# A change to a kernel

A Trainium2 kernel in Tile. Each change is traced through the code before it is run; then its result is given, and at the end why.

## The inputs

From the reference program:

~~~python
kernel_name = 'mk_sandwich_d2_jaxref_r8_d8c273'
~~~

The reference program's inputs, by name, type and shape:

~~~text
L0_attn_x: float32 [4, 1024, 128]
L0_attn_time_decay: float32 [128]
L0_attn_time_first: float32 [128]
L0_attn_time_shift: float32 [1, 1, 128]
L0_attn_Wk: float32 [128, 128]
L0_attn_Wv: float32 [128, 128]
L0_attn_Wr: float32 [128, 128]
L0_attn_Wck: float32 [512, 128]
L0_attn_Wcv: float32 [128, 512]
L0_attn_Wcr: float32 [128, 128]
L0_attn_ln1_w: float32 [128]
L0_attn_ln1_b: float32 [128]
L0_attn_ln2_w: float32 [128]
L0_attn_ln2_b: float32 [128]
L0_ffn_w_gate: float32 [16, 128]
L0_ffn_w1_e: float32 [16, 64, 128]
L0_ffn_w3_e: float32 [16, 64, 128]
L0_ffn_w2_e: float32 [16, 128, 64]
L0_ffn_w1_s: float32 [128, 128]
L0_ffn_w3_s: float32 [128, 128]
L0_ffn_w2_s: float32 [128, 128]
L1_attn_Wq: float32 [128, 128]
L1_attn_Wk: float32 [128, 128]
L1_attn_Wv: float32 [128, 128]
L1_attn_Wbeta: float32 [128, 32]
L1_attn_bbeta: float32 [32]
L1_attn_Wo: float32 [128, 128]
L1_attn_bo: float32 [128]
L1_attn_ln_gamma: float32 [128]
L1_attn_ln_beta: float32 [128]
L1_ffn_attn_norm_w: float32 [128]
L1_ffn_ffn_norm_w: float32 [128]
L1_ffn_wq: float32 [128, 128]
L1_ffn_wk: float32 [32, 128]
L1_ffn_wv: float32 [32, 128]
L1_ffn_wo: float32 [128, 128]
L1_ffn_gate_w: float32 [8, 128]
L1_ffn_expert_w: float32 [8, 128, 128]
~~~

## The kernel

This version passes the check below. Parts that the changes do not touch are left out, as marked.

~~~python
from collections import deque
from contextlib import ExitStack
import numpy as np
import concourse.bass as bass
import concourse.tile as tile
from concourse import mybir
from concourse.masks import make_causal_mask, make_identity
from concourse._compat import with_exitstack
FP = mybir.dt.float32
BF = mybir.dt.bfloat16
AF = mybir.ActivationFunctionType
ALU = mybir.AluOpType
AX = mybir.AxisListType
PSUM = bass.MemoryType.PSUM
P = 128
NB = 4
T = 1024
CH = 512
NH = T // CH
NBLK = T // P
MASKED = -1.0e30
VECS = [
    "time_first", "time_shift", "ln1_w", "ln1_b", "ln2_w", "ln2_b", "bo", "ln_gamma",
    "ln_beta", "attn_norm_w", "ffn_norm_w", "bbeta0", "bbeta1",
]
VI = {n: i for i, n in enumerate(VECS)}
def r3(ap, a):
    return ap.rearrange("p (a b) -> p a b", a=a)
@with_exitstack
def sandwich(ctx: ExitStack, tc: tile.TileContext, x, vecs, cmats, rope, wa, wb, wc, wd, out):
    nc = tc.nc
    const = ctx.enter_context(tc.tile_pool(name="const", bufs=1))
    dram = ctx.enter_context(tc.tile_pool(name="dram", bufs=2, space=bass.MemoryType.DRAM))
    for_a, for_b = ExitStack(), ExitStack()
    pa = for_a.enter_context(tc.tile_pool(name="pa", bufs=1, side="left"))
    pb = for_b.enter_context(tc.tile_pool(name="pb", bufs=1, side="right"))
    nc.scalar.preload_act_table_set("natural_log_exp_and_others")
    cm = const.tile([P, 3 * P + 64], FP, name="cm")
    nc.sync.dma_start(out=cm, in_=cmats)
    center, mean, selden = (cm[:, i * P : (i + 1) * P] for i in range(3))
    into = r3(cm[:, 3 * P :], 2)
    vt = const.tile([P, len(VECS)], FP, name="vt")
    nc.sync.dma_start(out=vt, in_=vecs)
    def vec(name):
        i = VI[name]
        return vt[:, i : i + 1]
    xT = [const.tile([P, T], FP, name=f"xT{b}") for b in range(NB)]
    means = const.tile([P, NB, NBLK], FP, name="means")
    xtok = {}
    def load_x(b, h):
        xt = pa.tile([P, 4, P], FP, tag="xtok", name="xtok", bufs=2)
        nc.sync.dma_start(out=xt, in_=x[b, h * CH : (h + 1) * CH, :].rearrange("(n p) c -> p n c", p=P))
        xtok[b, h] = xt
    load_x(0, 0)
    wat = pa.tile([P, 12, P], FP, name="wat", bufs=1)
    nc.sync.dma_start(out=wat, in_=wa.rearrange("p (a b) -> p a b", a=12))
    load_x(0, 1)
    wbt = pb.tile([P, 3 * 1024 + 3 * 128 + 16], FP, name="wbt")
    nc.sync.dma_start(out=wbt, in_=wb)
    wct = const.tile([P, 4 * P + 32], FP, name="wct", bufs=1)
    nc.sync.dma_start(out=wct, in_=wc)
    ident = const.tile([P, P], FP, name="ident")
    make_identity(nc, ident)
    def filled(val, name):
        t = const.tile([P, 1], FP, name=name)
        nc.gpsimd.memset(t, val)
        return t
    one = filled(1.0, "one")
    eps5 = filled(1e-5, "eps5")
    eps6 = filled(1e-6, "eps6")
    eps10 = filled(1e-10, "eps10")
    eps11 = filled(1e-11, "eps11")
    class Room:
        def __init__(self, pool, stage, bufs, sbuf=None, own=""):
            self.pool, self.stage, self.bufs, self.sbuf, self.own = pool, stage, bufs, sbuf, own
        def __call__(self, shape, name, dt=FP):
            return self.pool.tile(shape, dt, tag="mm" + self.stage, name=name, bufs=self.bufs)
        def scratch(self, tag, shape=(P, CH), bufs=2):
            return self.sbuf.tile(list(shape), FP, tag=tag + self.own, name=tag, bufs=bufs)
    def chunk(h):
        return slice(h * CH, (h + 1) * CH)
    def rstd(var, eps, scale=1.0, to=None):
        r = var if to is None else to
        nc.scalar.activation(r, var, AF.Ln, bias=eps, scale=scale)
        nc.scalar.activation(r, r, AF.Exp, scale=-0.5)
        return r
    def mean_square(pp, src, bias=0.0):
        sq = pp.scratch("rs")
        nc.scalar.activation(sq, src, AF.Square, bias=bias)
        return project(pp, mean, sq, "ln_v")
    def sigmoid(dst, src, plus=0.0):
        nc.vector.tensor_scalar(dst, src, plus, -41.0, ALU.add, ALU.max)
        nc.scalar.activation(dst, dst, AF.Exp, scale=-1.0)
        nc.scalar.activation(dst, dst, AF.Ln, bias=one)
        nc.scalar.activation(dst, dst, AF.Exp, scale=-1.0)
    def project(pp, lhsT, rhs, name):
        ps = pp([P, CH], name)
        nc.tensor.matmul(ps, lhsT=lhsT, rhs=rhs, start=True, stop=True)
        return ps
    def topk(vals, nb, n_e, k, restart, pool):
        v8 = pool.tile([P, nb, 8], FP, name="v8")
        for n in range(nb):
            nc.vector.max(out=v8[:, n, :], in_=vals[:, n, :])
        shape = [P, nb, n_e]
        thr = v8[:, :, k - 1 : k].to_broadcast(shape)
        sel = pool.tile(shape, FP, name="sel")
        nc.vector.tensor_tensor(sel, vals, thr, op=ALU.is_gt)
        eq = pool.tile(shape, FP, name="eq")
        nc.vector.tensor_tensor(eq, vals, thr, op=ALU.is_equal)
        left = pool.tile([P, nb, 1], FP, name="left")
        nc.vector.tensor_reduce(left, sel, AX.X, ALU.add)
        nc.vector.tensor_scalar(left, left, -1.0, float(k), ALU.mult, ALU.add)
        nth = pool.tile(shape, FP, name="nth")
        flat = "p n e -> p (n e)"
        nc.vector.tensor_tensor_scan(
            nth.rearrange(flat), restart.rearrange(flat), eq.rearrange(flat), 0.0,
            op0=ALU.mult, op1=ALU.add,
        )
        nc.vector.tensor_tensor(nth, nth, left.to_broadcast(shape), op=ALU.is_le)
        nc.vector.tensor_mul(eq, eq, nth)
        nc.vector.tensor_add(sel, sel, eq)
        return sel
    def restarts(nb, n_e, pool, name):
        t = pool.tile([P, nb, n_e], FP, name=name, bufs=1)
        nc.gpsimd.memset(t, 1.0)
        nc.gpsimd.memset(t[:, :, 0:1], 0.0)
        return t
    def normalized(w, nb, n_e, plus, pool):
        s = pool.tile([P, nb, 1], FP, name="wsum")
        nc.vector.tensor_reduce(s, w, AX.X, ALU.add)
        if plus:
            nc.vector.tensor_scalar_add(s, s, plus)
        nc.vector.reciprocal(s, s)
        nc.vector.tensor_mul(w, w, s.to_broadcast([P, nb, n_e]))
    nfirst = const.tile([P, 1], FP, name="nfirst")
    nc.gpsimd.tensor_scalar_mul(nfirst, vec("time_first"), -1.0)
    def stage_a(b, pp):
        own = pp.own
        ts = vec("time_shift")
        def buf(tag, shape=(P, CH), bufs=1):
            return pa.tile(list(shape), FP, tag=tag + own, name=tag, bufs=bufs)
        x1 = buf("x1", (P, T))
        h2 = buf("h2", (P, T + 1))
        carry = buf("carry", (P, 4), 2)
        nc.gpsimd.tensor_copy(carry[:, 0:1], ts)
        nc.gpsimd.memset(carry[:, 1:2], 0.0)
        nc.gpsimd.memset(carry[:, 2:3], 1.0)
        nc.gpsimd.memset(carry[:, 3:4], 0.0)
        def chained(tag, which):
            t = buf(tag, (P, CH + 1))
            nc.gpsimd.tensor_copy(t[:, 0:1], carry[:, which : which + 1])
            return t
        def keep(t, which, h):
            if h + 1 < NH:
                nc.gpsimd.tensor_copy(carry[:, which : which + 1], t[:, CH : CH + 1])
        def sigmoid_steps(dst, src, plus=0.0):
            nc.vector.tensor_scalar(dst, src, plus, -41.0, ALU.add, ALU.max)
            yield
            nc.scalar.activation(dst, dst, AF.Exp, scale=-1.0)
            nc.scalar.activation(dst, dst, AF.Ln, bias=one)
            nc.scalar.activation(dst, dst, AF.Exp, scale=-1.0)
            yield
        for h in range(NH):
            c = chunk(h)
            if (b, h) not in xtok:
                load_x(b, h)
            xt = xtok[b, h]
            at = means[:, b, h * 4 : h * 4 + 4]
            nc.vector.tensor_reduce(at, xt, AX.X, ALU.add)
            nc.vector.tensor_scalar_mul(at, at, 1.0 / P)
            nc.gpsimd.tensor_sub(xt, xt, at.unsqueeze(2).to_broadcast([P, 4, P]))
            yield
            pt = pp([P, CH], "x_t")
            for j in range(4):
                nc.tensor.transpose(pt[:, j * P : (j + 1) * P], xt[:, j, :], ident)
            nc.scalar.copy(xT[b][:, c], pt)
            yield
            var = mean_square(pp, xT[b][:, c])
            yield
            rs = rstd(var, eps5, to=pp.scratch("rs"))
            both = rstd(var, eps10, scale=1.0 + 1e-5)
            yield
            nc.gpsimd.tensor_mul(x1[:, c], xT[b][:, c], rs)
            hs = chained("hs", 0)
            nc.vector.scalar_tensor_tensor(
                hs[:, 1:], xT[b][:, c], vec("ln1_w"), both, op0=ALU.mult, op1=ALU.mult
            )
            nc.vector.tensor_scalar_add(hs[:, 1:], hs[:, 1:], vec("ln1_b"))
            keep(hs, 0, h)
            yield
            xxx = buf("xxx")
            nc.gpsimd.tensor_sub(xxx, hs[:, 1:], hs[:, :CH])
            nc.vector.scalar_tensor_tensor(xxx, xxx, ts, hs[:, 1:], op0=ALU.mult, op1=ALU.add)
            yield
            k, v, r = buf("k"), buf("v"), buf("r")
            nc.scalar.copy(k, project(pp, wat[:, 0, :], xxx, "k_ps"))
            nc.vector.tensor_copy(v, project(pp, wat[:, 1, :], xxx, "v_ps"))
            yield
            later_r = sigmoid_steps(r, project(pp, wat[:, 2, :], xxx, "r_ps"))
            mx = chained("mx", 1)
            nc.vector.tensor_tensor_scan(mx[:, 1:], k, k, mx[:, 0:1], op0=ALU.max, op1=ALU.max)
            keep(mx, 1, h)
            yield
            next(later_r)
            d = buf("d")
            nc.gpsimd.tensor_sub(d, mx[:, :CH], mx[:, 1:])
            nc.scalar.activation(d, d, AF.Exp)
            ss = chained("ss", 2)
            nc.gpsimd.tensor_sub(ss[:, 1:], k, mx[:, 1:])
            nc.scalar.activation(ss[:, 1:], ss[:, 1:], AF.Exp)
            yield
            nc.vector.tensor_tensor_scan(ss[:, 1:], d, ss[:, 1:], ss[:, 0:1], op0=ALU.mult, op1=ALU.add)
            keep(ss, 2, h)
            yield from later_r
            nc.scalar.activation(d, ss[:, :CH], AF.Ln)
            yield
            nc.vector.tensor_add(d, d, mx[:, :CH])
            nc.vector.tensor_sub(d, d, k)
            yield
            e1, e2 = mx[:, :CH], k
            nc.vector.tensor_scalar_min(e1, d, 0.0)
            nc.scalar.activation(e1, e1, AF.Exp)
            nc.vector.tensor_scalar_max(e2, d, 0.0)
            nc.scalar.activation(e2, e2, AF.Exp, scale=-1.0)
            yield
            nc.vector.tensor_mul(e2, e2, v)
            aa = chained("aa", 3)
            nc.vector.tensor_tensor_scan(aa[:, 1:], e1, e2, aa[:, 0:1], op0=ALU.mult, op1=ALU.add)
            keep(aa, 3, h)
            yield
            yield from sigmoid_steps(d, d, nfirst)
            o = xxx
            nc.gpsimd.tensor_sub(o, aa[:, :CH], v)
            nc.vector.tensor_mul(o, o, d)
            yield
            nc.gpsimd.tensor_add(o, o, v)
            nc.vector.tensor_mul(o, o, r)
            yield
            nc.gpsimd.tensor_add(x1[:, c], x1[:, c], o)
            yield
            pc_ = project(pp, center, x1[:, c], "ln_c")
            var = mean_square(pp, pc_)
            yield
            rs = rstd(var, eps5, to=pp.scratch("rs"))
            yield
            now = h2[:, 1 + h * CH : 1 + (h + 1) * CH]
            nc.vector.scalar_tensor_tensor(now, pc_, vec("ln2_w"), rs, op0=ALU.mult, op1=ALU.mult)
            nc.vector.tensor_scalar_add(now, now, vec("ln2_b"))
            yield
        nc.gpsimd.tensor_copy(h2[:, 0:1], h2[:, T : T + 1])
        for h in range(NH):
            c = chunk(h)
            now = h2[:, 1 + h * CH : 1 + (h + 1) * CH]
            xx2 = buf("xxx")
            nc.gpsimd.tensor_sub(xx2, h2[:, c], now)
            nc.vector.scalar_tensor_tensor(xx2, xx2, ts, now, op0=ALU.mult, op1=ALU.add)
            yield
            rc = buf("r")
            later_r = sigmoid_steps(rc, project(pp, wat[:, 11, :], xx2, "rc_ps"))
            next(later_r)
            kcs = []
            for j in range(4):
                kc = pa.tile([P, CH], FP, tag="kc", name="kc", bufs=4)
                nc.scalar.activation(kc, project(pp, wat[:, 3 + j, :], xx2, "kc_ps"), AF.Relu)
                nc.scalar.activation(kc, kc, AF.Square)
                kcs.append(kc)
            pv = pp([P, CH], "vv_ps")
            for j in range(4):
                nc.tensor.matmul(pv, lhsT=wat[:, 7 + j, :], rhs=kcs[j], start=(j == 0), stop=(j == 3))
            yield
            yield from later_r
            nc.vector.tensor_mul(rc, pv, rc)
            nc.gpsimd.tensor_add(rc, rc, x1[:, c])
            yield
            pc_ = project(pp, center, rc, "ln_c")
            var = mean_square(pp, pc_)
            yield
            rs = rstd(var, eps5, to=pp.scratch("rs"))
            yield
            nc.vector.tensor_mul(rc, pc_, rs)
            nc.gpsimd.tensor_add(xT[b][:, c], xT[b][:, c], rc)
            yield
    tri = pb.tile([P, 4, 4], FP, name="tri")
# ... lines 284 to 292 left out
    def centered(w3d, n, pool, name):
        m = pool.tile([P, n, 1], FP, name=name, bufs=1)
        nc.vector.tensor_reduce(m, w3d, AX.X, ALU.add)
        nc.vector.tensor_scalar_mul(m, m, 1.0 / P)
        nc.gpsimd.tensor_sub(w3d, w3d, m.to_broadcast([P, n, P]))
    centered(w2, 8, pb, "w2mean")
    centered(w2s.unsqueeze(1), 1, pb, "w2smean")
    ready_b = {}
    def gates_b(b, pp):
        n1 = []
        ready_b[b] = n1, dram.tile([16, 8, T], FP, tag="rows", name="rows")
        for h in range(NH):
            var = mean_square(pp, xT[b][:, chunk(h)])
            yield
            rs = rstd(var, eps5)
            n1.append(pb.tile([P, CH], FP, tag="n1", name="n1", bufs=3))
            nc.vector.tensor_mul(n1[h], xT[b][:, chunk(h)], rs)
            yield
        pg = pp([P, NBLK, 16], "gate_ps")
        for n in range(NBLK):
            nc.tensor.matmul(
                pg[:, n, :], lhsT=n1[n // 4][:, n % 4 * P : (n % 4 + 1) * P], rhs=wgate, start=True, stop=True
            )
        yield
        s = pb.tile([P, NBLK, 16], FP, name="s")
        nc.vector.tensor_scalar_max(s, pg, -87.0)
        nc.scalar.activation(s, s, AF.Exp, scale=-1.0)
        nc.vector.tensor_scalar_add(s, s, 1.0)
        nc.vector.reciprocal(s, s)
        pairs = s.rearrange("p n (a b) -> p (n a) b", b=2)
        hi = pb.tile([P, NBLK * 4, 2], FP, name="hi")
        lo = pb.tile([P, NBLK * 4, 2], FP, name="lo")
# ... lines 325 to 327 left out
        best = pb.tile([P, NBLK * 4], FP, name="best")
        nc.vector.tensor_max(best, hi[:, :, 0], hi[:, :, 1])
        second = pb.tile([P, NBLK * 4], FP, name="second")
        nc.vector.tensor_tensor(second, hi[:, :, 0], hi[:, :, 1], op=ALU.min)
        other = pb.tile([P, NBLK * 4], FP, name="other")
        nc.vector.tensor_max(other, lo[:, :, 0], lo[:, :, 1])
        nc.vector.tensor_max(second, second, other)
        nc.vector.tensor_add(best, best, second)
        shape = [P, NBLK, 4, 4]
        mine = r3(best, NBLK).unsqueeze(3).to_broadcast(shape)
        theirs = r3(best, NBLK).unsqueeze(2).to_broadcast(shape)
        gt = pb.tile(shape, FP, name="gt")
        nc.vector.tensor_tensor(gt, theirs, mine, op=ALU.is_gt)
        ge = pb.tile(shape, FP, name="ge")
        nc.vector.tensor_tensor(ge, theirs, mine, op=ALU.is_equal)
        nc.vector.tensor_mul(ge, ge, tri.unsqueeze(1).to_broadcast(shape))
        nc.vector.tensor_add(gt, gt, ge)
        allowed = pb.tile([P, NBLK, 4], FP, name="allowed")
        nc.vector.tensor_reduce(allowed, gt, AX.X, ALU.add)
        nc.vector.tensor_single_scalar(allowed, allowed, 2.0, op=ALU.is_lt)
        masked = pb.tile([P, NBLK, 16], FP, name="masked")
# ... lines 349 to 355 left out
        for h in range(NH):
# ... lines 357 to 359 left out
            comb = pb.tile([16, CH], FP, tag="comb", name="comb")
# ... lines 361 to 365 left out
    def stage_b(b, pp):
        n1, rows = ready_b.pop(b)
        pairs_of = rows.rearrange("(c e) k t -> c (e k) t", e=2)
        for h in range(NH):
# ... lines 370 to 372 left out
            def add_up(last):
                w, a = hid.pop(0)
                nc.tensor.matmul(py, lhsT=w, rhs=a, start=(w is w2s), stop=last)
            for j in [8, 0, 1, 2, 3, 4, 5, 6, 7]:
# ... lines 377 to 379 left out
                a = pb.tile([P, CH], FP, tag="hid", name="hid", bufs=4)
                nc.vector.tensor_scalar_max(a, pgate, -41.0)
                g = pb.tile([P, CH], FP, tag="g", name="g", bufs=2)
# ... lines 383 to 386 left out
                if not shared:
                    gate = pb.tile([P, CH], FP, tag="gate", name="gate", bufs=3)
# ... lines 389 to 404 left out
    wrot = const.tile([P, 2, P], FP, name="wrot", bufs=1)
    for i in range(2):
        src = wqk[i].rearrange("p (h a d) -> p h a d", a=2, d=4)
        dst = wrot[:, i, :].rearrange("p (h a d) -> p h a d", a=2, d=4)
        nc.gpsimd.tensor_copy(dst[:, :, 0, :], src[:, :, 1, :])
        nc.gpsimd.tensor_copy(dst[:, :, 1, :], src[:, :, 0, :])
    wbrep = const.tile([P, 2, P], FP, name="wbrep", bufs=1)
# ... lines 412 to 417 left out
    gcenter = const.tile([P, P], FP, name="gcenter", bufs=1)
    nc.vector.tensor_scalar_mul(gcenter, center, vec("ln_gamma"))
    less = const.tile([P, 2], FP, name="less", bufs=1)
    with tc.tile_pool(name="pp0", bufs=1, space=PSUM) as pp0:
        for i, name in enumerate(("bo", "ln_beta")):
            ps = pp0.tile([P, 1], FP, name="less_ps", bufs=1)
# ... lines 424 to 427 left out
    LAG = 8
    def wait_for_it():
        for _ in range(LAG):
            yield
    def mean_square_steps(pp, src):
        sq = pp.scratch("rs")
        nc.scalar.activation(sq, src, AF.Square)
        yield
        yield
        ps = project(pp, mean, sq, "ln_v")
        yield
        return ps
    def stage_c(b, pp, banks=None):
        own = {"n": 0}
        def state(i):
            if banks is None:
                return pc.tile([P, CH], FP, tag=f"st{i}", name=f"st{i}")
            tags = ["qs", "st0", "qs", "st1", "qs", "beta0", "qs", "st0", "qs", "st1", "beta1", "phi0"]
            tag = tags[own["n"] % len(tags)]
            own["n"] += 1
            return pc.tile([P, CH], FP, tag=tag, name=f"st{i}", bufs={"qs": 5, "st0": 2, "st1": 2}.get(tag, 1))
        behind_c = pc.tile([P, 2, 9], FP, tag="behind_c", name="behind_c")
        for h in range(NH):
            c = chunk(h)
            n2 = pc.tile([P, CH], FP, tag="n2", name="n2", bufs=1)
            if banks is None:
                phi = [pc.tile([P, CH], FP, tag=f"phi{i}", name=f"phi{i}", bufs=1) for i in range(2)]
                beta = [pc.tile([P, CH], FP, tag=f"beta{i}", name=f"beta{i}", bufs=1) for i in range(2)]
            else:
                phi = [
                    banks.tile([P, CH], FP, tag="q", name="q_phi"),
                    pc.tile([P, CH], FP, tag="phi1", name="phi1", bufs=1),
                ]
                beta = [banks.tile([P, CH], FP, tag=f"beta{i}", name=f"beta{i}_ps") for i in range(2)]
            turn = pc.tile([P, 2, CH], FP, tag="turn", name="turn", bufs=1)
# ... lines 463 to 470 left out
            v = pc.tile([P, CH], FP, tag="o", name="v")
            nc.scalar.copy(v, pv)
            yield
            rows = dram.tile([P, CH], FP, tag="v", name="v_rows")
            nc.sync.dma_start(out=rows, in_=v)
            by_e = rows.rearrange("(h e) t -> e h t", e=8)
            for i in range(2):
                straight = project(pp, wqk[i], n2, "qk_ps")
                yield
                u = pc.tile([P, CH], FP, tag="u", name="u", bufs=1)
                w = pc.tile([P, CH], FP, tag="w", name="w", bufs=1)
# ... lines 482 to 507 left out
            def fetch(e):
                values[e] = pc.tile([P, CH], FP, tag="vrep", name="vrep", bufs=3)
                nc.sync.dma_start(out=values[e], in_=by_e[e].unsqueeze(1).to_broadcast([16, 8, CH]))
            def keyed(e):
                kvs[e] = pc.tile([P, CH], FP, tag="kv", name="kv")
                nc.gpsimd.tensor_mul(kvs[e], values.pop(e), k)
            def scan(e, i):
                if i == 0:
                    sts[e] = [state(m) for m in range(2)]
                before = behind_c[:, i, e : e + 1]
                nc.vector.tensor_tensor_scan(
                    sts[e][i], beta[i], kvs[e], before if h else 0.0, op0=ALU.mult, op1=ALU.add,
                )
            def add(e):
                s0, s1 = sts.pop(e)
                if h + 1 < NH:
                    for i, st in enumerate((s0, s1)):
                        nc.scalar.copy(behind_c[:, i, e : e + 1], st[:, CH - 1 : CH])
                if banks is None:
                    sums_e[e] = [pc.tile([P, CH], FP, tag="qs", name="qs", bufs=5)]
                    nc.gpsimd.tensor_add(sums_e[e][0], s0, s1)
                else:
                    sums_e[e] = [s0, s1]
            def times_q(e):
                for s_ in sums_e[e]:
                    nc.vector.tensor_mul(s_, s_, q)
# ... lines 534 to 536 left out
            for n, e in enumerate(order + [None, None, None]):
# ... lines 538 to 545 left out
                yield
                if 1 <= n <= len(order):
                    add(order[n - 1])
                yield
                if 2 <= n <= len(order) + 1:
                    times_q(order[n - 2])
                yield
                if n == 3:
                    den = pp([P, CH], "den_ps")
                    parts = sums_e.pop(8)
                    for m, s_ in enumerate(parts):
                        nc.tensor.matmul(den, lhsT=selden, rhs=s_, start=(m == 0), stop=(m == len(parts) - 1))
                    yield
                    qz = pc.tile([P, CH], FP, tag="qz", name="qz", bufs=1)
                    nc.scalar.activation(qz, den, AF.Ln, bias=eps6)
                    nc.scalar.activation(qz, qz, AF.Exp, scale=-1.0)
                if n in ((7, 11) if banks is None else (6, 10)):
                    part = n // 8
                    pn = pp([P, CH], "num_ps")
                    four = [sums_e.pop(4 * part + e4) for e4 in range(4)]
                    for m in range(len(four[0])):
                        for e4 in range(4):
                            nc.tensor.matmul(
                                pn[32 * e4 : 32 * e4 + 32, :], lhsT=into[:, part, :], rhs=four[e4][m],
                                start=(m == 0), stop=(m == len(four[0]) - 1),
                            )
                    yield
                    o = pc.tile([P, CH], FP, tag="o", name="o")
                    nc.vector.tensor_mul(o, pn, qz)
                    os.append(o)
            yield
            po = pp([P, CH], "o_ps")
            for i in range(2):
                nc.tensor.matmul(po, lhsT=wo_c, rhs=os[i], start=(i == 0), stop=(i == 1))
            yield
            hh = pc.tile([P, CH], FP, tag="u", name="hh", bufs=1)
            nc.vector.scalar_tensor_tensor(hh, po, bo_c, n2, op0=ALU.add, op1=ALU.add)
            yield
            var = yield from mean_square_steps(pp, hh)
            rs = rstd(var, eps5)
            yield
            nc.vector.tensor_mul(hh, hh, rs)
            yield
            yield
            pg = project(pp, gcenter, hh, "g_ps")
            yield
            ho = pc.tile([P, CH], FP, tag="w", name="ho", bufs=1)
            nc.scalar.activation(ho, pg, AF.Identity, bias=beta_c)
            yield
            var = yield from mean_square_steps(pp, ho)
            rs = rstd(var, eps5)
            yield
            nc.vector.tensor_mul(ho, ho, rs)
            yield
            yield
            nc.gpsimd.tensor_add(xT[b][:, c], xT[b][:, c], ho)
            yield
    def whole(steps):
        for _ in steps:
            pass
    pp_c = ctx.enter_context(tc.tile_pool(name="pp1c", bufs=1, space=PSUM))
    banks_b, banks_a, banks_q = ExitStack(), ExitStack(), ExitStack()
    pp_b = banks_b.enter_context(tc.tile_pool(name="pp1b", bufs=1, space=PSUM))
    pp_a = banks_a.enter_context(tc.tile_pool(name="pp1a", bufs=1, space=PSUM))
    SIDE, BEHIND = 3, 12
    rooms_a = [Room(pp_a, "a", 3, pa, f"_{i}") for i in range(SIDE)]
    room_b = Room(pp_b, "b", 3, pb)
    running, waiting = [], list(range(NB))
    count = 0
    while running or waiting:
        if waiting and (len(running) == 0 or (len(running) < SIDE and count >= BEHIND)):
            b = waiting.pop(0)
            running.append(stage_a(b, rooms_a[b % SIDE]))
            count = 0
        running = [g for g in running if not next(g, True)]
        count += 1
    banks_a.close()
    for_a.close()
    pc = ctx.enter_context(tc.tile_pool(name="pc", bufs=2, side="left", reuse_waits="tile"))
    room_c = Room(pp_c, "c", 2, pc)
    def experts_b(b):
        ahead = gates_b(b + 1, room_b) if b + 1 < NB else iter(())
        for n, _ in enumerate(stage_b(b, room_b)):
            if n in (3, 5) or 10 < n < 18:
                next(ahead, None)
        whole(ahead)
    pp_q = banks_q.enter_context(tc.tile_pool(name="pp1q", bufs=1, space=PSUM, reuse_waits="tile"))
# ... lines 633 to 635 left out
    pk = ctx.enter_context(tc.tile_pool(name="pk", bufs=1, side="left", reuse_waits="tile"))
    pe = ctx.enter_context(tc.tile_pool(name="pe", bufs=2, side="left", reuse_waits="tile"))
    room_f = room_c
    wdt = pk.tile([P, 128 + 32 + 32 + 128 + 8], FP, name="wdt")
    nc.sync.dma_start(out=wdt, in_=wd[:, 0:328])
    identb = pk.tile([P, P], BF, name="identb")
    nc.gpsimd.tensor_copy(identb, ident)
    later = pk.tile([P, 4, P], BF, name="later")
    m = pe.tile([P, P], FP, tag="a", name="m", bufs=1)
# ... lines 645 to 649 left out
    QSCALE = float(1.0 / np.sqrt(8).astype(np.float32))
    KROWS, ROWS = 72, 75
    keys_r = [pk.tile([P, NH, 4, CH], BF, name=f"keys_r{i}") for i in range(2)]
    for kr in keys_r:
        nc.gpsimd.memset(kr[64:128], -1.0)
    def parts3(dst, src):
        nc.gpsimd.tensor_sub(src, src, dst[:, 0])
        nc.gpsimd.tensor_copy(dst[:, 1], src)
        nc.gpsimd.tensor_sub(dst[:, 2], src, dst[:, 1])
    n3s, qrs, vas, drams, sums, pavs = {}, {}, {}, {}, {}, {}
    held = deque()
    behind_it = deque()
    moving = deque()
    now, due = [0], []
    def later_on(ticks, fn):
        due.append((now[0] + ticks, fn))
    def heads(b, h):
        c = chunk(h)
        if h == 0:
            vas[b] = pe.tile([P, NBLK, 4, 32], FP, tag="va", name="va")
            nc.gpsimd.memset(vas[b], 0.0)
            nc.gpsimd.memset(vas[b][:, :, :, 8:9], 1.0)
            drams[b] = (
                dram.tile([NH, 3, P, CH], BF, tag="dq", name="dq"),
                dram.tile([NH, 3, 32, CH], BF, tag="dk", name="dk"),
            )
        dq, dk = drams[b]
        n3 = n3s[b, h] = pe.tile([P, CH], FP, tag="n3", name="n3", bufs=4)
        a = pe.tile([P, CH], FP, tag="a", name="a", bufs=1)
        var = yield from mean_square_steps(room_f, xT[b][:, c])
        rs = rstd(var, eps5, to=room_f.scratch("rs"))
        both = rstd(var, eps11, scale=1.0 + 1e-6)
        yield
        nc.gpsimd.tensor_mul(n3, xT[b][:, c], rs)
        nc.vector.scalar_tensor_tensor(a, xT[b][:, c], vec("attn_norm_w"), both, op0=ALU.mult, op1=ALU.mult)
        yield
        yield
        for w, n, scale, to, name in (
            (wdt[:, 128:160], 32, 1.0, dk, "k"), (wdt[:, 0:128], P, QSCALE, dq, "q"),
        ):
# ... lines 690 to 692 left out
            whole_ = pe.tile([n, CH], FP, tag="whole", name=name + "w", bufs=1)
            part = pe.tile([n, 3, CH], BF, tag="part", name=name + "p", bufs=2)
# ... lines 695 to 702 left out
        pv = room_f([P, 4, 32], "v_ps")
# ... lines 704 to 709 left out
    def spread(b, h):
        dq, dk = drams[b]
        kr = keys_r[b % 2]
        qr = qrs[b, h] = pe.tile([P, 16, CH], BF, tag="qr", name="qr")
# ... lines 714 to 725 left out
    def maxima(b, i):
# ... lines 727 to 731 left out
        ms = pe.tile([P, 2, 16], FP, tag="ms", name="ms", bufs=3)
# ... lines 733 to 746 left out
        def early(h):
            sc = to_max([P, CH], "sm")
            nc.tensor.matmul(sc, lhsT=qr[0:KROWS, h, tb], rhs=kr[0:KROWS, 0, h // 4, :], start=True, stop=True)
            nc.vector.tensor_reduce(ms[:, 1, h : h + 1], sc, AX.X, ALU.max)
        def rows():
            mp = pe.tile([P, 3, 16], BF, tag="mp", name="mp", bufs=3)
            left = pe.tile([P, 16], FP, tag="ml", name="ml", bufs=3)
# ... lines 754 to 760 left out
            def turned():
                pm = to_max([48, P], "m_ps", BF)
                nc.tensor.transpose(pm, mp.rearrange("p i h -> p (i h)"), identb)
                def kept():
                    mt = pe.tile([48, P], BF, tag="mt", name="mt", bufs=3)
                    nc.vector.tensor_copy(mt, pm)
                    def placed():
                        for k in range(3):
                            nc.sync.dma_start(
                                out=qr[KROWS + k : KROWS + k + 1, :, tb], in_=mt[16 * k : 16 * k + 16, :]
                            )
                        placed_rows.add((b, i))
                    later_on(3, placed)
# ... lines 774 to 779 left out
    def weighted(b, i):
        qr, kr, va = qrs[b, i // 4], keys_r[b % 2], vas[b]
        tb = slice(i % 4 * P, (i % 4 + 1) * P)
        def products():
            for _ in range(4):
                j, g, pr = held.popleft()[1:]
                if (j, g) == (0, 0):
                    pavs[b, i] = pp([P, CH], "av")
                nc.tensor.matmul(
                    pavs[b, i][32 * g : 32 * g + 32, :], lhsT=va[:, j, g, :], rhs=pr, start=(j == 0), stop=(j == i),
                )
            if j == i:
                later_on(1, finish)
        def unit(j, g):
# ... lines 794 to 798 left out
            pr = pd.tile([P, CH], FP, tag="pr", name="pr", bufs=10)
# ... lines 800 to 809 left out
        def finish():
            av = pd.tile([P, CH], FP, tag="avs", name="av_sb")
            nc.scalar.copy(av, pavs.pop((b, i)))
            if i % 4 == 0:
                sums[b, i // 4] = dram.tile([4, 4, 9, CH], FP, tag="sums", name="sums")
            to = sums[b, i // 4].rearrange("g r d t -> g d r t")
            def stored():
                for g in range(4):
                    nc.sync.dma_start(out=to[g][:, :, tb], in_=r3(av[32 * g : 32 * g + 9, :], 4))
                if i % 4 == 3:
                    behind_it.append(experts(b, i // 4))
            later_on(4, stored)
        return [lambda j=j, g=g: unit(j, g) for j in range(i + 1) for g in range(4)]
    def project_out(b, h):
        n3, of = n3s[b, h], sums.pop((b, h))
        num = pd.tile([P, CH], FP, tag="share", name="num", bufs=3)
        den = pd.tile([P, CH], FP, tag="every", name="den", bufs=4)
        heads_of = of.rearrange("g r d t -> (g r) d t")
        nc.sync.dma_start(out=den, in_=heads_of[:, 8:9].to_broadcast([16, 8, CH]))
        nc.sync.dma_start(out=num, in_=heads_of[:, 0:8])
        yield from wait_for_it()
        nc.scalar.activation(den, den, AF.Ln)
        nc.scalar.activation(den, den, AF.Exp, scale=-1.0)
# ... lines 833 to 842 left out
    def experts(b, h):
        yield from wait_for_it()
        yield from project_out(b, h)
        c = chunk(h)
        hT = n3s[b, h]
        n4 = pd.tile([P, CH], FP, tag="n4", name="n4", bufs=1)
        var = yield from mean_square_steps(room_f, hT)
        rs = rstd(var, eps6)
# ... lines 851 to 858 left out
        lg = pd.tile([P, 4, 8], FP, name="lg")
# ... lines 860 to 862 left out
        top = pd.tile([P, 4, 1], FP, name="top")
# ... lines 864 to 874 left out
        pt = room_f([8, CH], "comb_ps")
# ... lines 876 to 878 left out
        comb = pd.tile([8, CH], FP, tag="last", name="comb", bufs=1)
# ... lines 880 to 882 left out
        row = dram.tile([8, CH], FP, tag="row", name="row")
# ... lines 884 to 886 left out
        def spread_gate():
            every = pd.tile([P, CH], FP, tag="every", name="every", bufs=4)
            nc.sync.dma_start(out=every, in_=row[len(gates)].partition_broadcast(P))
            gates.append(every)
        for e in range(4):
            spread_gate()
        yield from wait_for_it()
        y = room_f([P, CH], "y")
        nc.tensor.matmul(y, lhsT=center, rhs=hT, start=True, stop=False)
        shares = []
        def weigh():
            shares.append(pd.tile([P, CH], FP, tag="share", name="share", bufs=3))
            nc.gpsimd.tensor_mul(shares[-1], n4, gates[len(shares) - 1])
# ... lines 900 to 913 left out
        var = yield from mean_square_steps(room_f, n4)
        rs = rstd(var, eps5)
# ... lines 916 to 925 left out
        last = pd.tile([P, 4, P], FP, tag="last", name="last", bufs=1)
        nc.vector.tensor_add(last, px, means[:, b, h * 4 : h * 4 + 4].unsqueeze(2).to_broadcast([P, 4, P]))
        for _ in range(4):
# ... lines 929 to 933 left out
    AHEAD = 2
# ... lines 935 to 944 left out
        done = 0
# ... lines 946 to 953 left out
    def front():
        for b in range(1, NB):
            if b >= 2:
                yield from stage_c(b, room_f)
            for h in range(NH):
                yield from heads(b, h)
                ready.add((b, h))
    coming = front()
    PER_TICK, PER_TICK_BEHIND = 0.5, 0.65
    owed = [0.0, 0.0]
    def advance():
        if next(coming, True):
            owed[0] = -1.0e9
    def tick():
        now[0] += 1
        while due and min(due, key=lambda d: d[0])[0] <= now[0]:
# ... lines 970 to 992 left out
    pd = ctx.enter_context(tc.tile_pool(name="pd", bufs=2, side="right", reuse_waits="tile"))
    pm, ps, pav = (
        ctx.enter_context(tc.tile_pool(name="pp2" + n, bufs=1, space=PSUM, reuse_waits="tile")) for n in "msd"
    )
    to_max, scores, pp = Room(pm, "m", 3), Room(ps, "s", 2), Room(pav, "d", 1)
    wexp = pd.tile([P, 8, P], FP, name="wexp", bufs=1)
# ... lines 999 to 1053 left out
    def rows(w):
        return w.reshape(-1, P, w.shape[1]).transpose(1, 0, 2).reshape(P, -1)
# ... lines 1056 to 1063 left out
    def by_d(w):
        return w.reshape(P, -1, 8).transpose(0, 2, 1).reshape(P, -1)
# ... lines 1066 to 1073 left out
def kernel(**inputs):
# ... lines 1075 to 1078 left out
    for name, a in _arrays(inputs).items():
        a = np.ascontiguousarray(a)
        arrays[f"in_{name}_dram"] = a
        args.append(nc.dram_tensor(f"in_{name}_dram", a.shape, mybir.dt.from_np(a.dtype), kind="ExternalInput").ap())
    out = nc.dram_tensor("out_0_dram", (NB, T, P), FP, kind="ExternalOutput").ap()
# ... lines 1084 to 1088 left out
~~~

## The check

Each version is built for the chip and then run in the instruction-level simulator with its race detector on. The run must end, and the outputs must be finite and agree with the reference within bounds. A version can fail by a data race, a semaphore race, a deadlock, NaN or inf, wrong values, a read of memory that it has not written, or a refusal by the build. The simulator fills memory that was never written with NaN and refuses most reads of bytes that still belong to an earlier tile. Tile gives a tile its slot at its first write; tiles of one tag take their slots in the order in which the code first writes them, while other ready work may be reordered; a deadlock over slots is found when the kernel is built. The race detector takes semaphore waits and drains, with what follows from them, as order. Queue order serves between TensorE's matmuls and transposes, except in the row-tile case below; on another engine it does not order a compute instruction's write after an earlier compute instruction's read, whatever the distance. It also counts as data races, when nothing orders them, two engines on one PSUM bank and 32-partition quadrant, reads included; two matmuls from different row tiles of one tiling mode into one bank and quadrant; and two Pool instructions in which different Q7 cores both read or both write the same 16 partitions, the cores being counted from each operand's start partition. A wait on an engine's compute instruction covers its earlier compute instructions. Most reads of SBUF or PSUM bytes last written under another tensor's name are refused, padding included.

## Change 1, to the kernel above

~~~diff
--- before.py
+++ after.py
@@ -71,12 +71,12 @@
     eps10 = filled(1e-10, "eps10")
     eps11 = filled(1e-11, "eps11")
     class Room:
-        def __init__(self, pool, stage, bufs, sbuf=None, own=""):
-            self.pool, self.stage, self.bufs, self.sbuf, self.own = pool, stage, bufs, sbuf, own
+        def __init__(self, pool, stage, bufs, sbuf=None, kept=2, own=""):
+            self.pool, self.stage, self.bufs, self.sbuf, self.kept, self.own = pool, stage, bufs, sbuf, kept, own
         def __call__(self, shape, name, dt=FP):
             return self.pool.tile(shape, dt, tag="mm" + self.stage, name=name, bufs=self.bufs)
-        def scratch(self, tag, shape=(P, CH), bufs=2):
-            return self.sbuf.tile(list(shape), FP, tag=tag + self.own, name=tag, bufs=bufs)
+        def scratch(self, tag, shape=(P, CH)):
+            return self.sbuf.tile(list(shape), FP, tag=tag + self.own, name=tag, bufs=self.kept)
     def chunk(h):
         return slice(h * CH, (h + 1) * CH)
     def rstd(var, eps, scale=1.0, to=None):
@@ -134,152 +134,159 @@
         nc.vector.tensor_mul(w, w, s.to_broadcast([P, nb, n_e]))
     nfirst = const.tile([P, 1], FP, name="nfirst")
     nc.gpsimd.tensor_scalar_mul(nfirst, vec("time_first"), -1.0)
-    def stage_a(b, pp):
-        own = pp.own
-        ts = vec("time_shift")
-        def buf(tag, shape=(P, CH), bufs=1):
-            return pa.tile(list(shape), FP, tag=tag + own, name=tag, bufs=bufs)
-        x1 = buf("x1", (P, T))
-        h2 = buf("h2", (P, T + 1))
-        carry = buf("carry", (P, 4), 2)
-        nc.gpsimd.tensor_copy(carry[:, 0:1], ts)
-        nc.gpsimd.memset(carry[:, 1:2], 0.0)
-        nc.gpsimd.memset(carry[:, 2:3], 1.0)
-        nc.gpsimd.memset(carry[:, 3:4], 0.0)
+    SETS, SEQS = 4, 3
+    ts = vec("time_shift")
+    of_sequence = {}
+    def sigmoid_steps(dst, src, plus=0.0):
+        nc.vector.tensor_scalar(dst, src, plus, -41.0, ALU.add, ALU.max)
+        yield
+        nc.scalar.activation(dst, dst, AF.Exp, scale=-1.0)
+        nc.scalar.activation(dst, dst, AF.Ln, bias=one)
+        nc.scalar.activation(dst, dst, AF.Exp, scale=-1.0)
+        yield
+    def time_mixing(b, h, pp):
+        own = f"_{(NH * b + h) % SETS}"
+        def buf(tag, shape=(P, CH)):
+            return pa.tile(list(shape), FP, tag=tag + own, name=tag, bufs=1)
+        if h == 0:
+            x1, h2, carry = (
+                pa.tile([P, n], FP, tag=f"{tag}_{b % SEQS}", name=tag, bufs=1)
+                for tag, n in (("x1", T), ("h2", T + 1), ("carry", 4))
+            )
+            of_sequence[b] = x1, h2, carry
+            nc.gpsimd.tensor_copy(carry[:, 0:1], ts)
+            nc.gpsimd.memset(carry[:, 1:2], 0.0)
+            nc.gpsimd.memset(carry[:, 2:3], 1.0)
+            nc.gpsimd.memset(carry[:, 3:4], 0.0)
+        x1, h2, carry = of_sequence[b]
         def chained(tag, which):
             t = buf(tag, (P, CH + 1))
             nc.gpsimd.tensor_copy(t[:, 0:1], carry[:, which : which + 1])
             return t
-        def keep(t, which, h):
+        def keep(t, which):
             if h + 1 < NH:
                 nc.gpsimd.tensor_copy(carry[:, which : which + 1], t[:, CH : CH + 1])
-        def sigmoid_steps(dst, src, plus=0.0):
-            nc.vector.tensor_scalar(dst, src, plus, -41.0, ALU.add, ALU.max)
-            yield
-            nc.scalar.activation(dst, dst, AF.Exp, scale=-1.0)
-            nc.scalar.activation(dst, dst, AF.Ln, bias=one)
-            nc.scalar.activation(dst, dst, AF.Exp, scale=-1.0)
-            yield
-        for h in range(NH):
-            c = chunk(h)
-            if (b, h) not in xtok:
-                load_x(b, h)
-            xt = xtok[b, h]
-            at = means[:, b, h * 4 : h * 4 + 4]
-            nc.vector.tensor_reduce(at, xt, AX.X, ALU.add)
-            nc.vector.tensor_scalar_mul(at, at, 1.0 / P)
-            nc.gpsimd.tensor_sub(xt, xt, at.unsqueeze(2).to_broadcast([P, 4, P]))
-            yield
-            pt = pp([P, CH], "x_t")
-            for j in range(4):
-                nc.tensor.transpose(pt[:, j * P : (j + 1) * P], xt[:, j, :], ident)
-            nc.scalar.copy(xT[b][:, c], pt)
-            yield
-            var = mean_square(pp, xT[b][:, c])
-            yield
-            rs = rstd(var, eps5, to=pp.scratch("rs"))
-            both = rstd(var, eps10, scale=1.0 + 1e-5)
-            yield
-            nc.gpsimd.tensor_mul(x1[:, c], xT[b][:, c], rs)
-            hs = chained("hs", 0)
-            nc.vector.scalar_tensor_tensor(
-                hs[:, 1:], xT[b][:, c], vec("ln1_w"), both, op0=ALU.mult, op1=ALU.mult
-            )
-            nc.vector.tensor_scalar_add(hs[:, 1:], hs[:, 1:], vec("ln1_b"))
-            keep(hs, 0, h)
-            yield
-            xxx = buf("xxx")
-            nc.gpsimd.tensor_sub(xxx, hs[:, 1:], hs[:, :CH])
-            nc.vector.scalar_tensor_tensor(xxx, xxx, ts, hs[:, 1:], op0=ALU.mult, op1=ALU.add)
-            yield
-            k, v, r = buf("k"), buf("v"), buf("r")
-            nc.scalar.copy(k, project(pp, wat[:, 0, :], xxx, "k_ps"))
-            nc.vector.tensor_copy(v, project(pp, wat[:, 1, :], xxx, "v_ps"))
-            yield
-            later_r = sigmoid_steps(r, project(pp, wat[:, 2, :], xxx, "r_ps"))
-            mx = chained("mx", 1)
-            nc.vector.tensor_tensor_scan(mx[:, 1:], k, k, mx[:, 0:1], op0=ALU.max, op1=ALU.max)
-            keep(mx, 1, h)
-            yield
-            next(later_r)
-            d = buf("d")
-            nc.gpsimd.tensor_sub(d, mx[:, :CH], mx[:, 1:])
-            nc.scalar.activation(d, d, AF.Exp)
-            ss = chained("ss", 2)
-            nc.gpsimd.tensor_sub(ss[:, 1:], k, mx[:, 1:])
-            nc.scalar.activation(ss[:, 1:], ss[:, 1:], AF.Exp)
-            yield
-            nc.vector.tensor_tensor_scan(ss[:, 1:], d, ss[:, 1:], ss[:, 0:1], op0=ALU.mult, op1=ALU.add)
-            keep(ss, 2, h)
-            yield from later_r
-            nc.scalar.activation(d, ss[:, :CH], AF.Ln)
-            yield
-            nc.vector.tensor_add(d, d, mx[:, :CH])
-            nc.vector.tensor_sub(d, d, k)
-            yield
-            e1, e2 = mx[:, :CH], k
-            nc.vector.tensor_scalar_min(e1, d, 0.0)
-            nc.scalar.activation(e1, e1, AF.Exp)
-            nc.vector.tensor_scalar_max(e2, d, 0.0)
-            nc.scalar.activation(e2, e2, AF.Exp, scale=-1.0)
-            yield
-            nc.vector.tensor_mul(e2, e2, v)
-            aa = chained("aa", 3)
-            nc.vector.tensor_tensor_scan(aa[:, 1:], e1, e2, aa[:, 0:1], op0=ALU.mult, op1=ALU.add)
-            keep(aa, 3, h)
-            yield
-            yield from sigmoid_steps(d, d, nfirst)
-            o = xxx
-            nc.gpsimd.tensor_sub(o, aa[:, :CH], v)
-            nc.vector.tensor_mul(o, o, d)
-            yield
-            nc.gpsimd.tensor_add(o, o, v)
-            nc.vector.tensor_mul(o, o, r)
-            yield
-            nc.gpsimd.tensor_add(x1[:, c], x1[:, c], o)
-            yield
-            pc_ = project(pp, center, x1[:, c], "ln_c")
-            var = mean_square(pp, pc_)
-            yield
-            rs = rstd(var, eps5, to=pp.scratch("rs"))
-            yield
-            now = h2[:, 1 + h * CH : 1 + (h + 1) * CH]
-            nc.vector.scalar_tensor_tensor(now, pc_, vec("ln2_w"), rs, op0=ALU.mult, op1=ALU.mult)
-            nc.vector.tensor_scalar_add(now, now, vec("ln2_b"))
-            yield
-        nc.gpsimd.tensor_copy(h2[:, 0:1], h2[:, T : T + 1])
-        for h in range(NH):
-            c = chunk(h)
-            now = h2[:, 1 + h * CH : 1 + (h + 1) * CH]
-            xx2 = buf("xxx")
-            nc.gpsimd.tensor_sub(xx2, h2[:, c], now)
-            nc.vector.scalar_tensor_tensor(xx2, xx2, ts, now, op0=ALU.mult, op1=ALU.add)
-            yield
-            rc = buf("r")
-            later_r = sigmoid_steps(rc, project(pp, wat[:, 11, :], xx2, "rc_ps"))
-            next(later_r)
-            kcs = []
-            for j in range(4):
-                kc = pa.tile([P, CH], FP, tag="kc", name="kc", bufs=4)
-                nc.scalar.activation(kc, project(pp, wat[:, 3 + j, :], xx2, "kc_ps"), AF.Relu)
-                nc.scalar.activation(kc, kc, AF.Square)
-                kcs.append(kc)
-            pv = pp([P, CH], "vv_ps")
-            for j in range(4):
-                nc.tensor.matmul(pv, lhsT=wat[:, 7 + j, :], rhs=kcs[j], start=(j == 0), stop=(j == 3))
-            yield
-            yield from later_r
-            nc.vector.tensor_mul(rc, pv, rc)
-            nc.gpsimd.tensor_add(rc, rc, x1[:, c])
-            yield
-            pc_ = project(pp, center, rc, "ln_c")
-            var = mean_square(pp, pc_)
-            yield
-            rs = rstd(var, eps5, to=pp.scratch("rs"))
-            yield
-            nc.vector.tensor_mul(rc, pc_, rs)
-            nc.gpsimd.tensor_add(xT[b][:, c], xT[b][:, c], rc)
-            yield
+        c = chunk(h)
+        xt = xtok.pop((b, h))
+        at = means[:, b, h * 4 : h * 4 + 4]
+        nc.vector.tensor_reduce(at, xt, AX.X, ALU.add)
+        nc.vector.tensor_scalar_mul(at, at, 1.0 / P)
+        nc.gpsimd.tensor_sub(xt, xt, at.unsqueeze(2).to_broadcast([P, 4, P]))
+        yield
+        pt = pp([P, CH], "x_t")
+        for j in range(4):
+            nc.tensor.transpose(pt[:, j * P : (j + 1) * P], xt[:, j, :], ident)
+        nc.scalar.copy(xT[b][:, c], pt)
+        if NH * b + h + 2 < NB * NH:
+            load_x(*divmod(NH * b + h + 2, NH))
+        yield
+        var = mean_square(pp, xT[b][:, c])
+        yield
+        rs = rstd(var, eps5, to=pp.scratch("rs"))
+        both = rstd(var, eps10, scale=1.0 + 1e-5)
+        yield
+        nc.gpsimd.tensor_mul(x1[:, c], xT[b][:, c], rs)
+        hs = chained("hs", 0)
+        nc.vector.scalar_tensor_tensor(
+            hs[:, 1:], xT[b][:, c], vec("ln1_w"), both, op0=ALU.mult, op1=ALU.mult
+        )
+        nc.vector.tensor_scalar_add(hs[:, 1:], hs[:, 1:], vec("ln1_b"))
+        keep(hs, 0)
+        yield
+        xxx = buf("xxx")
+        nc.gpsimd.tensor_sub(xxx, hs[:, 1:], hs[:, :CH])
+        nc.vector.scalar_tensor_tensor(xxx, xxx, ts, hs[:, 1:], op0=ALU.mult, op1=ALU.add)
+        yield
+        k, v, r = buf("k"), buf("v"), buf("r")
+        nc.scalar.copy(k, project(pp, wat[:, 0, :], xxx, "k_ps"))
+        nc.vector.tensor_copy(v, project(pp, wat[:, 1, :], xxx, "v_ps"))
+        yield
+        later_r = sigmoid_steps(r, project(pp, wat[:, 2, :], xxx, "r_ps"))
+        mx = chained("mx", 1)
+        nc.vector.tensor_tensor_scan(mx[:, 1:], k, k, mx[:, 0:1], op0=ALU.max, op1=ALU.max)
+        keep(mx, 1)
+        yield
+        next(later_r)
+        d = buf("d")
+        nc.gpsimd.tensor_sub(d, mx[:, :CH], mx[:, 1:])
+        nc.scalar.activation(d, d, AF.Exp)
+        ss = chained("ss", 2)
+        nc.gpsimd.tensor_sub(ss[:, 1:], k, mx[:, 1:])
+        nc.scalar.activation(ss[:, 1:], ss[:, 1:], AF.Exp)
+        yield
+        nc.vector.tensor_tensor_scan(ss[:, 1:], d, ss[:, 1:], ss[:, 0:1], op0=ALU.mult, op1=ALU.add)
+        keep(ss, 2)
+        yield from later_r
+        nc.scalar.activation(d, ss[:, :CH], AF.Ln)
+        yield
+        nc.vector.tensor_add(d, d, mx[:, :CH])
+        nc.vector.tensor_sub(d, d, k)
+        yield
+        e1, e2 = mx[:, :CH], k
+        nc.vector.tensor_scalar_min(e1, d, 0.0)
+        nc.scalar.activation(e1, e1, AF.Exp)
+        nc.vector.tensor_scalar_max(e2, d, 0.0)
+        nc.scalar.activation(e2, e2, AF.Exp, scale=-1.0)
+        yield
+        nc.vector.tensor_mul(e2, e2, v)
+        aa = chained("aa", 3)
+        nc.vector.tensor_tensor_scan(aa[:, 1:], e1, e2, aa[:, 0:1], op0=ALU.mult, op1=ALU.add)
+        keep(aa, 3)
+        yield
+        yield from sigmoid_steps(d, d, nfirst)
+        o = xxx
+        nc.gpsimd.tensor_sub(o, aa[:, :CH], v)
+        nc.vector.tensor_mul(o, o, d)
+        yield
+        nc.gpsimd.tensor_add(o, o, v)
+        nc.vector.tensor_mul(o, o, r)
+        yield
+        nc.gpsimd.tensor_add(x1[:, c], x1[:, c], o)
+        yield
+        pc_ = project(pp, center, x1[:, c], "ln_c")
+        var = mean_square(pp, pc_)
+        yield
+        rs = rstd(var, eps5, to=pp.scratch("rs"))
+        yield
+        now = h2[:, 1 + h * CH : 1 + (h + 1) * CH]
+        nc.vector.scalar_tensor_tensor(now, pc_, vec("ln2_w"), rs, op0=ALU.mult, op1=ALU.mult)
+        nc.vector.tensor_scalar_add(now, now, vec("ln2_b"))
+        yield
+    def channel_mixing(b, h, pp):
+        x1, h2, _ = of_sequence[b]
+        if h == 0:
+            nc.gpsimd.tensor_copy(h2[:, 0:1], h2[:, T : T + 1])
+        c = chunk(h)
+        now = h2[:, 1 + h * CH : 1 + (h + 1) * CH]
+        xx2 = pa.tile([P, CH], FP, tag="xx2", name="xx2", bufs=2)
+        nc.gpsimd.tensor_sub(xx2, h2[:, c], now)
+        nc.vector.scalar_tensor_tensor(xx2, xx2, ts, now, op0=ALU.mult, op1=ALU.add)
+        yield
+        rc = pa.tile([P, CH], FP, tag="rc", name="rc", bufs=2)
+        later_r = sigmoid_steps(rc, project(pp, wat[:, 11, :], xx2, "rc_ps"))
+        next(later_r)
+        kcs = []
+        for j in range(4):
+            kc = pa.tile([P, CH], FP, tag="kc", name="kc", bufs=4)
+            nc.scalar.activation(kc, project(pp, wat[:, 3 + j, :], xx2, "kc_ps"), AF.Relu)
+            nc.scalar.activation(kc, kc, AF.Square)
+            kcs.append(kc)
+        pv = pp([P, CH], "vv_ps")
+        for j in range(4):
+            nc.tensor.matmul(pv, lhsT=wat[:, 7 + j, :], rhs=kcs[j], start=(j == 0), stop=(j == 3))
+        yield
+        yield from later_r
+        nc.vector.tensor_mul(rc, pv, rc)
+        nc.gpsimd.tensor_add(rc, rc, x1[:, c])
+        yield
+        pc_ = project(pp, center, rc, "ln_c")
+        var = mean_square(pp, pc_)
+        yield
+        rs = rstd(var, eps5, to=pp.scratch("rs"))
+        yield
+        nc.vector.tensor_mul(rc, pc_, rs)
+        nc.gpsimd.tensor_add(xT[b][:, c], xT[b][:, c], rc)
+        yield
     tri = pb.tile([P, 4, 4], FP, name="tri")
     nc.gpsimd.memset(tri, 0.0)
     for g in range(1, 4):
@@ -607,17 +614,32 @@
     banks_b, banks_a, banks_q = ExitStack(), ExitStack(), ExitStack()
     pp_b = banks_b.enter_context(tc.tile_pool(name="pp1b", bufs=1, space=PSUM))
     pp_a = banks_a.enter_context(tc.tile_pool(name="pp1a", bufs=1, space=PSUM))
-    SIDE, BEHIND = 3, 12
-    rooms_a = [Room(pp_a, "a", 3, pa, f"_{i}") for i in range(SIDE)]
+    rooms_a = Room(pp_a, "a", 3, pa, 4), Room(pp_c, "c", 2, pa, 2, "m")
     room_b = Room(pp_b, "b", 3, pb)
-    running, waiting = [], list(range(NB))
-    count = 0
-    while running or waiting:
-        if waiting and (len(running) == 0 or (len(running) < SIDE and count >= BEHIND)):
-            b = waiting.pop(0)
-            running.append(stage_a(b, rooms_a[b % SIDE]))
-            count = 0
-        running = [g for g in running if not next(g, True)]
+    BEHIND, BEHIND_MIX = 6, 4
+    running, behind_a = [], []
+    done = set()
+    coming_a = [(b, h) for b in range(NB) for h in range(NH)]
+    count = count_mix = BEHIND
+    while running or behind_a or coming_a:
+        if coming_a and count >= BEHIND:
+            b, h = coming_a[0]
+            free = sum(kind == "time" for kind, *_ in running) < SETS
+            if free and (b < SEQS or {("mix", b - SEQS, k) for k in range(NH)} <= done):
+                running.append(("time", b, h, time_mixing(b, h, rooms_a[0])))
+                coming_a.pop(0)
+                count = 0
+        for item in list(running):
+            kind, b, h, steps = item
+            if next(steps, True):
+                running.remove(item)
+                done.add((kind, b, h))
+                if kind == "time" and {("time", b, k) for k in range(NH)} <= done:
+                    behind_a += [("mix", b, k, channel_mixing(b, k, rooms_a[1])) for k in range(NH)]
+        if behind_a and count_mix >= BEHIND_MIX:
+            running.append(behind_a.pop(0))
+            count_mix = 0
+        count_mix += 1
         count += 1
     banks_a.close()
     for_a.close()
~~~

### Trace

1. Hunks in order.
   - `Room`: `bufs` of `scratch` moves into a constructor field `kept=2`, placed before `own`.
   - `stage_a` is split into `time_mixing(b, h, pp)` and `channel_mixing(b, h, pp)`. Tags of `pa`: four sets `_{(NH*b+h)%4}` for hs, xxx, k, v, r, mx, d, ss, aa; three for x1, h2, carry (`_{b%3}`, one buf each); new tags xx2 and rc, two bufs each. `load_x` is now called two halves ahead.
   - Driver: room "a" (3 PSUM bufs, kept 4), a second room on `pp_c` (tag "mmc", 2 bufs, scratch tag "rsm", kept 2), BEHIND 6 and BEHIND_MIX 4.

2. Constructor arguments. `Room(pp_a, "a", 3, pa, 4)` gives kept=4, own="". `Room(pp_c, "c", 2, pa, 2, "m")` gives kept=2, own="m". The other calls (`Room(pp_b, "b", 3, pb)`, `Room(pp_c, "c", 2, pc)`, `Room(pm, "m", 3)`, `Room(ps, "s", 2)`, `Room(pav, "d", 1)`) pass nothing past `sbuf`. Every printed scratch call is `scratch("rs")`. Closed.

3. Driver, first trips. `count` starts at 6, so half 0 starts at iteration 0, half 1 at 6, half 2 at 12, half 3 at 18. `time_mixing` has 22 yields: segments s0 to s21, then the ending call s22. Half 0 ends at iteration 22; half 4 starts at 24. Does half 4 meet live tiles of half 0 in set 0? Half 0 has written its last instruction by then, and `free` demands fewer than four running.

4. Last trips. Half 6 (b=3) needs both mixes of b=0. Half 1 ends at 28; mix(0,0) is appended at 28 and ends at 36; mix(0,1) is appended at 32, runs 33 to 40, done at 40. Half 6 starts at 41 and half 7 at 47. Tags x1_0, h2_0 and carry_0 are first written for b=3 with every accessor of b=0 already in the program. Mixes are queued only when both halves of a sequence are in `done`, which only the second ending half triggers, so each is queued once. The loop ends with all three lists empty.

5. Carry. Half (b,0) reads `carry[:, which:which+1]` and later `keep` writes it; (b,1) reads it in the same segment 6 iterations later. For aa: (0,0) keeps at iteration 13, (0,1) reads at 19. `e1` overwrites `mx[:, :CH]` at s12, while `keep(mx, 1)` copied column CH at s7. `h == 0` initialises all four columns before any read. Tracked dependencies carry the rest, as program order is right.

6. h2 column 0. `h2[:, 0:1]` is written in mix(b,0) m0 from column T, which (b,1) wrote at s21. mix(b,0) reads columns 0 to 511, mix(b,1) reads 512 to 1023 and 513 to 1024, all written by the time halves. xT[b] is added to in m6, after all time reads of that sequence.

7. xtok. Two bufs. Half n pops at s0 and at s1, after its four transposes, calls `load_x(*divmod(n+2, 2))`: n=0 gives (1,0), n=1 gives (1,1), n=5 gives (3,1), n=6 gives 8, not below 8. Half 2 starts at iteration 12, after half 0's s1 at iteration 1. The load reuses the slot of half n, whose readers all precede it. No KeyError and no cycle.

8. PSUM tag "mma", 3 slots. With offsets of 6, one period allocates k, v; then C, V2 (s19), R (s7), pt (s1); then V (s2). Can pt find no slot for ever? C, V2 and R are live as pt is asked for. R frees at the following s8 `tensor_scalar`, V2 at s20 with an rs scratch, C at s21. None of these needs pt: the rs order is sq(s19), rs(s20), sq(s2), rs(s3), and rs(s20) comes before the sq that depends on pt. The waiting write clears.

9. The shifted alignment. Iteration 43: C and V2 of half 4, V of half 6: three live, no more asked before 45, where C and V go. Iterations 48 and 49: R and pt of halves 6 and 7, then C, V2 of half 5, R released by half 6's s8, then V of half 7. The copy out of pt is independent, so three slots suffice.

10. PSUM tag "mmc", 2 slots. A mix has m0 to m6 plus an ending call, spaced at least 4. m1 of the next runs with m5 of the one before, older first. Live then is C' of the older until m6, whose `tensor_mul(rc, pc_, rs)` needs only its own rs. rc_ps and each kc_ps are read at once; pv is live to m3, and m4 asks for pc_ and ln_v after it. rc lives m1 to m6 with 2 bufs, the third comes at m9. kc has 4 bufs, all read by the pv matmuls. rsm takes sq at m4 and rs at m5, 2 bufs. No cycle. Banks: 2 + 3 + 3 = 8.

11. Space, in bytes per partition. The `pa` pool:
   - xtok 4096, wat 6144, kc 8192: 18432.
   - Four sets of 4 × 2080 + 5 × 2048 = 18560: 74240.
   - Three sequences of 4096 + 4128 + 32 = 8256: 24768.
   - xx2, rc 8192; rs 8192; rsm 4096.
   - Sum 137920, some 27 KB above before.
   
   const: 1792 + 64 + 16384 + 128 + 2176 + 512 + 6 × 32 + 1024 + 1024 + 512 + 32 + 32 = 23872. `pb` printed: 13888 + 64 + 64 + 6144 + 512 + 512 + 384 + 1024 + 128 + 512 + 2048 + 8192 + 4096 + 6144 + 4096 = 47808. The top-k tiles, if they sit in `pb`, add about 2368. Total 211968 against about 208 KiB, the usable size in the Trainium skill's "SBUF — State Buffer". That fits by about 1 KB. Lines of `gates_b` and `stage_b` are left out, so the total is not fully formed; the printed lines do not exceed the limit.

12. Names and operands. `ts`, `sigmoid_steps` and `of_sequence` are defined before use; `done` as a set is apart from `done = 0` in a later nested function. The generator expression makes three tiles with explicit names. Pool instructions touch only SBUF: `tensor_sub(xx2, ...)`, `tensor_add(rc, rc, x1)`, with PSUM left to Vector and Scalar (`tensor_mul(rc, pv, rc)` has one PSUM input). Bank sharing between Scalar's Square of pc_ and Vector's read of it is serialised per tile, as before the split.

13. Weighing. Order, values, slots and PSUM all close. The riskiest new access is the reuse of x1_0, h2_0 and carry_0 by b=3, closed by `{("mix", b - SEQS, k) for k in range(NH)} <= done`. The remaining risk is SBUF space, close to the limit with some lines unseen. The forecast is a pass, with a build refusal for space as the main alternative.

Verdict before the run: it passes the check (chance of passing: 79 in 100).

### Result

The version passed the check. It also gave the right result on a Trainium2 chip.

## Why change 1 passed

A near version deadlocked:

~~~text
DeadlockException: Deadlock detected!
Tile ln_c_659 (needed by I-660, InstMatmult from kernel.py::98) is waiting for a slot of tag 'mmc' of pool 'pp1c' (bufs=2); all of that tag's slots are held by ln_c_653, ln_v_657.
If the tiles on a line above must be live at the same time, raise bufs= for their tag or give some of them another tag.
  line 1102, in kernel: with tile.TileContext(nc) as tc:
~~~

From that version to this one:

~~~diff
--- before.py
+++ after.py
@@ -72,10 +72,10 @@
     eps11 = filled(1e-11, "eps11")
     class Room:
-        def __init__(self, pool, stage, bufs, sbuf=None, kept=2):
-            self.pool, self.stage, self.bufs, self.sbuf, self.kept = pool, stage, bufs, sbuf, kept
+        def __init__(self, pool, stage, bufs, sbuf=None, kept=2, own=""):
+            self.pool, self.stage, self.bufs, self.sbuf, self.kept, self.own = pool, stage, bufs, sbuf, kept, own
         def __call__(self, shape, name, dt=FP):
             return self.pool.tile(shape, dt, tag="mm" + self.stage, name=name, bufs=self.bufs)
         def scratch(self, tag, shape=(P, CH)):
-            return self.sbuf.tile(list(shape), FP, tag=tag, name=tag, bufs=self.kept)
+            return self.sbuf.tile(list(shape), FP, tag=tag + self.own, name=tag, bufs=self.kept)
     def chunk(h):
         return slice(h * CH, (h + 1) * CH)
@@ -615,12 +615,12 @@
     pp_b = banks_b.enter_context(tc.tile_pool(name="pp1b", bufs=1, space=PSUM))
     pp_a = banks_a.enter_context(tc.tile_pool(name="pp1a", bufs=1, space=PSUM))
-    rooms_a = Room(pp_a, "a", 3, pa, 6), Room(pp_c, "c", 2, pa, 6)
+    rooms_a = Room(pp_a, "a", 3, pa, 4), Room(pp_c, "c", 2, pa, 2, "m")
     room_b = Room(pp_b, "b", 3, pb)
-    BEHIND = 6
-    running = []
+    BEHIND, BEHIND_MIX = 6, 4
+    running, behind_a = [], []
     done = set()
     coming_a = [(b, h) for b in range(NB) for h in range(NH)]
-    count = BEHIND
-    while running or coming_a:
+    count = count_mix = BEHIND
+    while running or behind_a or coming_a:
         if coming_a and count >= BEHIND:
             b, h = coming_a[0]
@@ -636,5 +636,9 @@
                 done.add((kind, b, h))
                 if kind == "time" and {("time", b, k) for k in range(NH)} <= done:
-                    running += [("mix", b, k, channel_mixing(b, k, rooms_a[1])) for k in range(NH)]
+                    behind_a += [("mix", b, k, channel_mixing(b, k, rooms_a[1])) for k in range(NH)]
+        if behind_a and count_mix >= BEHIND_MIX:
+            running.append(behind_a.pop(0))
+            count_mix = 0
+        count_mix += 1
         count += 1
     banks_a.close()
~~~

The tightest place is the two-slot tag `mmc`, where `channel_mixing` holds `pc_` from its projection until `tensor_mul(rc, pc_, rs)`, two segments later.

In the near version both mixes of a sequence joined `running` together and stepped in lockstep. In the shared iteration the first took `ln_c` and `ln_v`, filling `mmc`, and the second then asked for its own `ln_c`. The message shows this: `ln_c_659` waits while `ln_c_653` and `ln_v_657` hold both slots.

Both releases need the first mix's `rs`. That is likely the other half of the cycle, since the message does not name it: its first write follows the second mix's `sq` in tag `rs`, and that `sq` needs the waiting `ln_c`. The rule, from the stated check, is that tiles of one tag are first written in code order. Six scratch buffers do not change that order.

Here `if behind_a and count_mix >= BEHIND_MIX` admits one mix per four iterations. The older mix's m5 meets the newer's m1, older first. Its `Ln` has released `ln_v`, so the newer mix's `rc_ps`, four `kc_ps` and `pv` pass through one slot while `ln_c` keeps the other. m6 then frees `ln_c`.

The own tag `rsm` also takes mix scratch out of the time halves' order. Which of the two edits suffices alone was not run.

The trace in hindsight. The forecast was right. Step 10 decided it: spacing of at least four, m5 beside m1, older first, `ln_c` live to m6. It did not spell out that the order of scratch tiles could close a cycle between two mixes, though step 8 applied that order to tag `mma`. The counts were redone: half 1 ends at iteration 28, the mixes end at 36 and 40, half 6 starts at 41, the SBUF sum is 211968 against about 208 KiB, and PSUM is 8 banks. Step 6 is incomplete: mix(b,0) also reads columns 1 to 512, already written. Step 11 rested partly on left-out lines and on the placement of the top-k tiles. The result settles the doubt that the build might lack space, but not that exact total.

To carry over. When generators sharing a small PSUM tag are rescheduled, line up their segments by iteration and check that each held tile's release does not need a scratch tile whose first write follows, in its tag, that of a scratch tile which needs another generator's waiting PSUM tile.
